# A change to a kernel

A Trainium2 kernel in raw Bass. Each change is traced through the code before it is run; then its result is given, and at the end why.

## The inputs

From the reference program:

~~~python
kernel_name = 'mk_prb_d2_jaxref_r8_f5b2c4'
~~~

The reference program's inputs, by name, type and shape:

~~~text
L0_attn_x: float32 [16, 256, 128]
L0_attn_Wq: float32 [128, 128]
L0_attn_Wk: float32 [128, 128]
L0_attn_Wv: float32 [128, 128]
L0_attn_Wo: float32 [128, 128]
L0_ffn_Wg: float32 [128, 8]
L0_ffn_bg: float32 [8]
L0_ffn_W1: float32 [8, 128, 512]
L0_ffn_b1: float32 [8, 512]
L0_ffn_W2: float32 [8, 512, 128]
L0_ffn_b2: float32 [8, 128]
L1_attn_w_qkv: float32 [128, 384]
L1_attn_w_proj: float32 [128, 128]
L1_attn_b_proj: float32 [128]
L1_ffn_W_r: float32 [128, 128]
L1_ffn_W_k: float32 [128, 128]
L1_ffn_W_v: float32 [128, 128]
L1_ffn_mu_r: float32 [128]
L1_ffn_mu_k: float32 [128]
~~~

## The kernel

This version passes the check below. Parts that the changes do not touch are left out, as marked.

~~~python
import functools
from contextlib import ExitStack
import numpy as np
import concourse.bass as bass
from concourse import mybir
P = 128
D = 128
H, DH = 16, 8
B, T = 16, 256
TOK = B * T
NT = TOK // P
GT = 4
NG = NT // GT
NE, HID, TOPK = 8, 512, 2
# ... lines 15 to 22 left out
for _name, _n in (("ident", P), ("head_mask", P + H), ("cos", 2 * DH), ("sin", 2 * DH), ("first", NE),
# ... lines 24 to 28 left out
def constant_table():
# ... lines 30 to 34 left out
    put("ident", row == col)
# ... lines 36 to 38 left out
    put("head_mask", np.concatenate([row // DH == col // DH, row // DH == np.arange(H)[None, :]], 1))
    put("iota", col + 0 * row)
    half = DH // 2
# ... lines 42 to 44 left out
    for name, a in (("cos", np.concatenate([cos, cos], 1)), ("sin", np.concatenate([sin, -sin], 1))):
        put(name, a.reshape(2, P, DH).transpose(1, 0, 2).reshape(P, -1))
# ... lines 47 to 53 left out
def build(nc, x_in, Wq, Wk, Wv, Wo, Wg, bg, W1, b1, W2, b2, w_qkv, w_proj, b_proj, W_r, W_k, W_v,
# ... lines 55 to 57 left out
    ALU, ACT, AX = mybir.AluOpType, mybir.ActivationFunctionType, mybir.AxisListType
    ds = bass.ds
    st = ExitStack()
    def sbuf(name, shape, dt=f32):
        return st.enter_context(nc.sbuf_tensor(name, shape, dt))
    def sem(name):
        return st.enter_context(nc.semaphore(name))
# ... lines 65 to 67 left out
    def const(name):
        lo, hi = CONSTS[name]
        return cst[:, lo:hi]
    def passing(name):
        lo, hi = CONSTS[name]
        return cq[:, lo - NKEPT:hi - NKEPT]
    ident = const("ident")
# ... lines 75 to 79 left out
    NQ = 3 * D + NE
    DA = D + H
    NW = 2 * D + DA
    qkv = sbuf("qkv", [P, NT * NW])
    qkv3 = qkv[:, :].rearrange("p (n c) -> p n c", c=NW)
# ... lines 85 to 90 left out
    w_in = sbuf("w_in", [P, NQ])
# ... lines 92 to 136 left out
    E9 = DH + 1
    HED = H * E9 * DH
    outer = [sbuf(f"outer{n}", [P, HED])[:, :] for n in range(2)]
    high = [sbuf(f"high{n}", [P, HED], f32r)[:, :] for n in range(3)]
    low = [sbuf(f"low{n}", [P, HED], f32r)[:, :] for n in range(3)]
    def kept(r, p):
        return 2 if r else p
# ... lines 144 to 151 stand in the diff
        return b[:, lo * NT * NE:(lo + n) * NT * NE]
    chosen = phi_all[:, 0:TOPK * (NT + 1) * NE // 2].bitcast(bf16).rearrange("p (k a e) -> p k a e", k=TOPK, e=NE)
    oh = chosen[:, :, 1:, :]
    lg, eqs = (routing(outer[1], n, 1).rearrange("p (a e) -> p a e", e=NE) for n in (2, 3))
    masked, behind = (routing(cq, n, 1).rearrange("p (a e) -> p a e", e=NE) for n in (0, 1))
    prod = routing(cq, 2, 2).rearrange("p (k a e) -> p k a e", k=TOPK, e=NE)
    NPRE = NE * (NT + 1)
# ... lines 159 to 170 left out
    BY_SCALAR = (2, 3, 4, 5)
    def valued(g):
        return sum(n in BY_SCALAR for n in range(g + 1)), sum(n not in BY_SCALAR for n in range(g + 1))
    rden = sbuf("rden", [P, 2 * H])[:, :].rearrange("p (t h) -> p t h", t=2)
    def row(n):
        return r32[:, n, :]
    late = sbuf("late", [P, 2 * D + 2 * P + 2 * H * E9])
# ... lines 178 to 183 stand in the diff
    gate_of_all = yT0[:, 0:NT * NE].rearrange("p (a e) -> p a e", e=NE)
    ps_all = st.enter_context(nc.psum_tensor("banks", [P, 8 * 512], f32))
    ps = [ps_all[:, n * 512:(n + 1) * 512] for n in range(8)]
    consts_in, passing_in, wts_in, late_in = sem("consts_in"), sem("passing_in"), sem("wts_in"), sem("late_in")
    x_loaded = [sem(f"x_loaded{g}") for g in range(NG)]
    w_late_in, w_late_ps, w_late_ready = sem("w_late_in"), sem("w_late_ps"), sem("w_late_ready")
    wT_ps, wT_ready = sem("wT_ps"), sem("wT_ready")
# ... lines 191 to 206 left out
    rope_ready, rot_ready, rot_last, exp_part, phi_parts, phi_ready = (
        sem("rope_ready"), sem("rot_ready"), sem("rot_last"), sem("exp_part"), sem("phi_parts"), sem("phi_ready"))
    xg_in = [sem(f"xg_in{n}") for n in range(NX)]
    w1_in = [sem(f"w1_in{n}") for n in range(NX)]
    w2_in = sem("w2_in")
    xgT_ps, xgT_ready, up_ps, gelu_ready = sem("xgT_ps"), sem("xgT_ready"), sem("up_ps"), sem("gelu_ready")
    down_ps, ye_ready = sem("down_ps"), sem("ye_ready")
    ye_out = [sem(f"ye_out{n}") for n in range(NX)]
    y_filled = sem("y_filled")
    high_ready, low_ready, low_third = sem("high_ready"), sem("low_ready"), sem("low_third")
    outer_ready, cum_ps, cq_ready, sums_ready, y_ready = (
# ... lines 218 to 223 stand in the diff
        return not isinstance(g, int) or g >= n
    def till(g, n):
        return not isinstance(g, int) or g <= n
    def moments(v, layer, g, n):
        for k in range(GT):
            last = nc.vector.bn_stats(stats[n][:, k, :], x_sb[:, ds(g * GT + k, 1), :])
        last.then_inc(ln_stats[layer], 1)
# ... lines 231 to 234 left out
    def deviation(pool, layer, g, n):
        pool.wait_ge(ln_mv[layer], g + 1)
        step = 3 * g - (layer == 0 and g > 0)
        nc.gpsimd.tensor_tensor(ve[n][:, :], mv[n][:, :, 1], eps4[:, :], ALU.add).then_inc(deviation_step[layer], 1)
# ... lines 239 to 243 left out
        nc.gpsimd.tensor_tensor(minus[n][:, :], mv[n][:, :, 0], rstd[n][:, :], ALU.mult).then_inc(deviation_step[layer], 1)
# ... lines 245 to 260 left out
    def normalise_first(v):
        v.wait_ge(deviation_step[0], 2)
        for k in range(GT):
            nc.vector.tensor_scalar(xn[0][:, k, :], x_sb[:, k, :], mv[0][:, k, 0:1], rstd[0][:, k:k + 1],
                                    ALU.subtract, ALU.mult).then_inc(xn_ready[0], 1)
    def keep_warm(n, bank=2):
        for _ in range(n):
            nc.tensor.matmul(ps[bank], zeros_bf[:, :], zeros_bf[:, :].unsqueeze(1).broadcast_to([P, 4, P]),
                             start=True, stop=True)
    def xT_first(pe):
        for h in range(2):
            for t in range(2):
                pe.wait_ge(xn_ready[0], 2 * h + t + 1)
                last = nc.tensor.transpose(ps[h][:, t * P:(t + 1) * P], xn[0][:, 2 * h + t, :], ident)
            last.then_inc(xT_ps, 1)
            keep_warm(1)
    def xT_tensor(pe, g, p):
        pe.wait_ge(xn_ready[0], g + GT)
        pe.wait_ge(xT_ready, max(g, 2))
        for k in range(GT):
            last = nc.tensor.transpose(ps[p][:, k * P:(k + 1) * P], xn[g % NB][:, k, :], ident)
# ... lines 282 to 286 left out
    def values1_half(pe, g, h, p):
# ... lines 288 to 290 left out
        for t in range(2):
            last = nc.tensor.matmul(ps[6 + h][:, t * NV:(t + 1) * NV], xT[p][:, 2 * h + t, :], w_in[:, 2 * D:NQ],
# ... lines 293 to 296 left out
    def queries1_tensor(pe, g, h, p):
        if g * 2 + h >= 3:
            pe.wait_ge(rope_ready, g * 2 + h - 2)
        for t in range(2):
            last = nc.tensor.matmul(qk_bank(g, h)[:, t * 2 * D:(t + 1) * 2 * D], xT[p][:, 2 * h + t, :], w_in[:, 0:2 * D],
                                    start=True, stop=True)
        last.then_inc(qk_ps, 1)
    def xT_first_scalar(act):
        for h in range(2):
            act.wait_ge(xT_ps, h + 1)
            nc.scalar.copy(xT[0][:, 2 * h:2 * h + 2, :].rearrange("p a b -> p (a b)"), ps[h][:, 0:2 * P]
                           ).then_inc(xT_ready, 1)
    def xT_scalar(act, g, p):
# ... lines 310 to 312 left out
        nc.scalar.copy(xT[p][:, :, :].rearrange("p a b -> p (a b)"), ps[p]).then_inc(xT_ready, 1)
    def values1_scalar(act, g, h):
        act.wait_ge(v_ps, g * 2 + h + 1)
        nc.scalar.copy(qkv3[:, ds(g * GT + 2 * h, 2), 2 * D:NQ],
                       ps[6 + h][:, 0:2 * NV].rearrange("p (t c) -> p t c", t=2)).then_inc(v_raw, 1)
    def by_position(name):
        return const(name).rearrange("p (t d) -> p t d", d=DH).unsqueeze(2).broadcast_to([P, 2, 2 * H, DH])
    def rope_products(v, g, h):
        v.wait_ge(qk_ps, g * 2 + h + 1)
        raw = qk_bank(g, h).rearrange("p (t h d) -> p t h d", t=2, d=DH)
        for name, a in (("cos", qkv3), ("sin", qk_exp)):
            last = nc.vector.tensor_tensor(a[:, ds(g * GT + 2 * h, 2), 0:2 * D].rearrange("p t (h d) -> p t h d", d=DH),
                                           raw, by_position(name), ALU.mult)
# ... lines 326 to 332 left out
    def place_biases(act):
        act.wait_ge(bias_rows, 16 * 18)
        nc.scalar.copy(bias[:, :], bias_raw).then_inc(bias_ready, 1)
    def rope_terms(g, f):
        half = DH // 2
        q = qkv3[:, ds(g * GT, GT), 0:2 * D].rearrange("p t (h d) -> p t h d", d=DH)
        e = qk_exp[:, ds(g * GT, GT), :].rearrange("p t (h d) -> p t h d", d=DH)
        return q[:, :, :, f * half:(f + 1) * half], e[:, :, :, (1 - f) * half:(2 - f) * half]
    def rope_sum(pool, g):
        pool.wait_ge(rope_ready, g * 2 + 2)
        for f in range(2):
            a, b = rope_terms(g, f)
            last = nc.gpsimd.tensor_tensor(a, a, b, ALU.add)
        last.then_inc(rot_ready, 1)
    BY_VECTOR = (NG - 2, NG - 1)
    def rope_sum_vector(v, g, f):
        v.wait_ge(rope_ready, g * 2 + 2)
        a, b = rope_terms(g, f)
        nc.vector.tensor_tensor(a, a, b, ALU.add).then_inc(rot_last, 1)
    def exp_relu(act, g):
        if g in BY_VECTOR:
            act.wait_ge(rot_last, 2 * BY_VECTOR.index(g) + 2)
        else:
            act.wait_ge(rot_ready, g + 1)
        nc.scalar.activation(qk_exp[:, ds(g * GT, GT), :], qkv3[:, ds(g * GT, GT), 0:2 * D], ACT.Exp).then_inc(exp_part, 1)
        if g < NG - 1:
            relu(act, g)
    def relu(act, g):
        act.wait_ge(exp_part, g + 1)
        q = qkv3[:, ds(g * GT, GT), 0:2 * D]
# ... lines 363 to 377 left out
    def turns_tensor(pe):
        pe.wait_ge(turn_key, 1)
        pe.wait_ge(v_raw, NG * 2)
        nc.tensor.matmul(ps[6][:, 0:NSP], ones_r[:, :].bitcast(f32), by_turn[:, 0, :], start=True, stop=True
# ... lines 382 to 387 left out
    READY_AT = (20, 25)
    SUMS_AT = tuple(1 + i * 33 // 16 + 2 * sum(i > n for n in READY_AT) for i in range(NT + 2))
# ... lines 390 to 398 left out
    def gather_y(pool, g, n):
        k, i = n // GT, g * GT + n % GT
        if n == 0:
            for m in range(NX):
                pool.wait_ge(ye_out[m], 16 * len(range(m, slots_till(g), NX)))
            pool.wait_ge(phi_ready, 2 * (g + 1))
# ... lines 405 to 413 left out
    def store(sp, base, s, at):
        j, n = slot(base, s), s % NX
        sp.wait_ge(ye_ready, j + 1)
        sp.dma_start(y_dram.rearrange("(s r) d -> s r d", r=P)[ds(at, 1), :, :].rearrange("a r d -> r (a d)"), ye[n][:, :]
# ... lines 418 to 425 left out
    def xg_transpose(pe, base, s):
# ... lines 427 to 430 left out
        batches = sum(at + 2 < j for at in Y_STEP)
        if batches:
            pe.wait_ge(yT_ready, batches)
        nc.tensor.transpose(ps[6][:, 0:P], xg[n][:, :], ident).then_inc(xgT_ps, 1)
    SLOT_BANKS = (4, 7, 3)
    def slot_bank(j):
        return ps[SLOT_BANKS[j % 3]]
    def up(pe, base, s):
# ... lines 439 to 443 left out
        for c in range(NC):
            last = nc.tensor.matmul(slot_bank(j)[:, c * P:(c + 1) * P], w1[n][:, c * P:(c + 1) * P], xgT[p][:, :],
                                    start=True, stop=True)
        last.then_inc(up_ps, 1)
    def down(pe, base, s, e):
        j, p = slot(base, s), s % 2
# ... lines 450 to 455 stand in the diff
                                    start=(c == 0), stop=(c == NC - 1))
        last.then_inc(down_ps, 1)
    def xgT_copy(act, base, s):
        j, p = slot(base, s), s % 2
        act.wait_ge(xgT_ps, j + 1)
        if from_(j, 2):
            act.wait_ge(up_ps, j - 1)
        nc.scalar.copy(xgT[p][:, :], ps[6][:, 0:P]).then_inc(xgT_ready, 1)
    def gelu(act, base, s, e):
        j, p = slot(base, s), s % 2
        act.wait_ge(up_ps, j + 1)
        if from_(j, 2):
            act.wait_ge(down_ps, j - 1)
        for c in range(NC):
            last = nc.scalar.activation(hidT[p][:, c, :], slot_bank(j)[:, c * P:(c + 1) * P], ACT.Gelu_apprx_tanh,
                                        bias=b1T[:, ds(e * NC + c, 1)])
        last.then_inc(gelu_ready, 1)
# ... lines 473 to 478 stand in the diff
    def some(base, s):
        return not isinstance(base, int) or 0 <= base + s < NS
    def expert_tensor(pe, base, s, expert, between=None, batch=None):
        if base + s == -1:
            up(pe, base, s + 1)
        if some(base, s + 2):
# ... lines 485 to 509 left out
    def phi(v, b, p):
        v.wait_ge(phi_parts, b // 2 + 1)
        nc.vector.scalar_tensor_tensor(out=phib[p][:, :, :], in0=qk_exp[:, ds(b * 2, 2), :], scalar=1.0,
                                       in1=qkv3[:, ds(b * 2, 2), 0:2 * D], op0=ALU.min, op1=ALU.add).then_inc(phi_ready, 1)
    def outer_of(r):
        return outer[r].rearrange("p (e h d) -> p e h d", e=E9, d=DH)
    def attn_keys(act, b, r, p):
        act.wait_ge(phi_ready, b + 1)
# ... lines 518 to 522 left out
        nc.scalar.copy(outer_of(r)[:, DH, :, :], phib[p][:, r, D:2 * D].rearrange("p (h d) -> p h d", d=DH)
                       ).then_inc(den_ready, 1)
    def attn_outer(v, b, r, p):
        k = phib[p][:, r, D:2 * D].rearrange("p (h d) -> p h d", d=DH)
        vv = qkv3[:, b * 2 + r, 2 * D:3 * D].rearrange("p (e h) -> p e h", h=H)
# ... lines 528 to 532 left out
        if r == 0:
            v.wait_ge(phi_ready, b + 1)
        nc.vector.tensor_tensor(outer_of(r)[:, 0:DH, :, :],
                                k.unsqueeze(1).broadcast_to([P, DH, H, DH]),
                                vv.unsqueeze(3).broadcast_to([P, DH, H, DH]), ALU.mult).then_inc(outer_ready, 1)
    def attn_high(act, b, r, p):
        i = b * 2 + r
# ... lines 540 to 546 stand in the diff
        n = kept(r, p)
        cols = slice(0, HED if b * 2 + r == 0 else THIRD)
        nc.vector.tensor_tensor(low[n][:, cols], outer[r][:, cols], high[n].bitcast(f32)[:, cols], ALU.subtract
                                ).then_inc(low_ready, 1)
    def attn_low_third(pool, i):
        b, r = i // 2, i % 2
        n = kept(r, b % 2)
        pool.wait_ge(high_ready, i + 1)
        if r == 1 and 1 <= b <= B - 2:
            pool.wait_ge(phi_ready, b + 2)
        pool.wait_ge(low_ready, i + 1)
        pool.wait_ge(cum_ps, i)
# ... lines 559 to 579 stand in the diff
        v.wait_ge(cum_ps, i + 1)
# ... lines 581 to 596 stand in the diff
    def attn_divide(v, b):
        v.wait_ge(rden_ready, b + 1)
        if from_(b, 1):
            v.wait_ge(yT_ps, b)
        nc.vector.scalar_tensor_tensor(out=y_tok.rearrange("p (t h e) -> p t h e", t=2, e=DH),
                                       in0=rden.unsqueeze(3).broadcast_to([P, 2, H, DH]), scalar=1.0 / EPS_DEN,
                                       in1=sums[:, :, :, 0:DH], op0=ALU.min, op1=ALU.mult).then_inc(y_ready, 1)
    def attn_transpose(pe, b):
# ... lines 605 to 607 left out
        if b % 2 == 0:
            nc.tensor.transpose(ps[6][:, 3 * P:4 * P], gate_row[:, b * NGR:(b + 2) * NGR], ident)
        for t in range(2):
            last = nc.tensor.transpose(ps[6][:, P + t * P:P + (t + 1) * P], y_tok[:, t * P:(t + 1) * P], ident)
        last.then_inc(yT_ps, 1)
    def attn_yT(act, b):
# ... lines 614 to 616 left out
        if b % 2 == 0:
            nc.scalar.copy(gT[:, :], ps[6][:, 3 * P:4 * P])
        nc.scalar.copy(yT0, ps[6][:, P:3 * P]).then_inc(yT_ready, 1)
    def attn_tokens_bank(pe):
        nc.tensor.matmul(ps[5][:, 0:2 * D], zeros_bf[:, :], zeros_bf[:, :].unsqueeze(1).broadcast_to([P, 2, P]),
                         start=True, stop=False, skip_group_check=True).then_inc(tokens_bank, 1)
    def attn_tokens(act, b):
# ... lines 624 to 627 left out
        nc.scalar.copy(ps[5][:, 0:2 * D].rearrange("p (t c) -> p t c", t=2), x_sb[:, 2 * b:2 * b + 2, :]
                       ).then_inc(tokens_put, 1)
    def attn_project(pe, b):
# ... lines 631 to 637 left out
        cols = slice(b % 2 * 2 * D, (b % 2 + 1) * 2 * D)
        nc.tensor.matmul(ps[5][:, 0:2 * D], gT[:, :], bias[:, cols], start=False, stop=True,
                         skip_group_check=True).then_inc(o_ps, 1)
    def attn_x(act, b):
        act.wait_ge(o_ps, b + 1)
        nc.scalar.copy(x_sb[:, 2 * b:2 * b + 2, :], ps[5][:, 0:2 * D].rearrange("p (t c) -> p t c", t=2)
                       ).then_inc(x_attn, 1)
    Y_STEP = [SUMS_AT[2 * b + 2] + 1 for b in range(B)]
    def steps(eng, expert_step, even, odd, first=None, second=None, third=None, last=None):
        for j in range(-2, SUMS_AT[-1] + 2):
            if first and j == SUMS_AT[0] - 2:
                first()
            between = None
            if j == SUMS_AT[0] - 2:
                between = second
            elif j == SUMS_AT[0] - 1:
                between = third
            elif j in SUMS_AT:
                between = functools.partial(even, SUMS_AT.index(j))
            elif j - 1 in SUMS_AT:
                between = functools.partial(odd, SUMS_AT.index(j - 1))
            elif last and j == SUMS_AT[NT] - 1:
                between = last
            expert_step(eng, 0, j, between=between, batch=Y_STEP.index(j) if j in Y_STEP else None)
    at = [0]
    def view(n):
        at[0] += n
        return qkv[:, at[0] - n:at[0]]
# ... lines 666 to 671 left out
    v_aug = view(GT * DA).rearrange("p (n c) -> p n c", c=DA)
    kvm = view(2 * DA).rearrange("p (b c) -> p b c", c=DA)
    rcp = view(GT * H).rearrange("p (n h) -> p n h", h=H)
# ... lines 675 to 679 left out
    assert at[0] <= NT * NW
    kv_bank = ps_all[:, 2 * 512:4 * 512].rearrange("p (n c) -> p n c", c=2 * D)
    nd_bank = ps_all[:, 6 * 512:8 * 512].rearrange("p (n c) -> p n c", c=256)
    y_in = [sem(f"y_in{g}") for g in range(NG)]
    x1_part, x1_tile = sem("x1_part"), sem("x1_tile")
    xT2_ps, xT2_ready, mu_x, mixed = sem("xT2_ps"), sem("xT2_ready"), sem("mu_x"), sem("mixed")
    q_ps, kv_ps, r_ps, kf_ps = sem("q_ps"), sem("kv_ps"), sem("r_ps"), sem("kf_ps")
# ... lines 687 to 693 stand in the diff
    out_done = [sem("out_done0"), sem("out_done1")]
    y1_half, yT1_half_ps, yT1_half, pr_half, res_half = (
        sem("y1_half"), sem("yT1_half_ps"), sem("yT1_half"), sem("pr_half"), sem("res_half"))
    pads, rest_last = sem("pads"), sem("rest_last")
    def x1_of(g):
        return x_sb[:, ds(g * GT, GT), :].rearrange("p a c -> p (a c)")
    def combine(v, g, lo=0, hi=GT):
        def part(n, k):
            i = g * GT + n
            return nc.vector.scalar_tensor_tensor(out=x_sb[:, i, :], in0=y_moe[:, i, k, :], scalar=sel[k][:, i:i + 1],
                                                  in1=x_sb[:, i, :], op0=ALU.mult, op1=ALU.add)
# ... lines 705 to 715 left out
    def xT2_transpose(pe, g):
# ... lines 717 to 719 left out
        else:
            pe.wait_ge(cq_ready, NT)
        if from_(g, 3):
            pe.wait_ge(yT1_ready, g - 2)
        for n in range(GT):
            last = nc.tensor.transpose(ps[1][:, n * P:(n + 1) * P], xn[g % NB][:, n, :], ident)
# ... lines 726 to 728 left out
    def xT2_copy(act, g, p):
# ... lines 730 to 733 left out
        nc.scalar.copy(xT2_of(p)[:, :, 1:T + 1], ps[1].rearrange("p (b t) -> p b t", t=T)).then_inc(xT2_ready, 1)
# ... lines 735 to 742 left out
    def mix(v, g, p):
        v.wait_ge(mu_x, g + 1)
        for m in range(2):
            t = mix_t[p][m].rearrange("p (b t) -> p b t", t=T)
            last = nc.vector.scalar_tensor_tensor(out=t, in0=xT2_of(p)[:, :, 0:T], scalar=one_mu[:, m:m + 1],
                                                  in1=t, op0=ALU.mult, op1=ALU.add)
        last.then_inc(mixed, 1)
# ... lines 750 to 756 stand in the diff
        v.wait_ge(qparts, g + 1)
        if from_(g, 1):
            v.wait_ge(nd_ps, g)
        nc.vector.scalar_tensor_tensor(out=phi_q, in0=e_q, scalar=1.0, in1=r_q, op0=ALU.min, op1=ALU.add
                                       ).then_inc(phiq_ready, 1)
    def square_keys(v, g):
        v.wait_ge(relu_ready, g + 1)
        if from_(g, 1):
# ... lines 765 to 771 stand in the diff
                                const("head_mask").unsqueeze(1).broadcast_to([P, 2, DA]), ALU.mult
                                ).then_inc(KV_ready, 1)
    def divide(v, g):
        v.wait_ge(nd_ps, g + 1)
        nc.vector.reciprocal(rcp, nd_bank[:, :, D:DA]).then_inc(rcp_ready, 1)
        v.wait_ge(rcp_ready, g + 1)
        if from_(g, 1):
            v.wait_ge(yT1_ps, g)
        nc.vector.tensor_tensor(y1.rearrange("p (n h d) -> p n h d", h=H, d=DH),
                                nd_bank[:, :, 0:D].rearrange("p n (h d) -> p n h d", d=DH),
                                rcp.unsqueeze(3).broadcast_to([P, GT, H, DH]), ALU.mult).then_inc(y1_ready, 1)
    def ffn(v, g, p):
# ... lines 784 to 787 left out
        nc.vector.scalar_tensor_tensor(out=res[p], in0=tanh_r, scalar=1.0, in1=ps[5], op0=ALU.add, op1=ALU.mult
                                       ).then_inc(ffn_ready, 1)
    def add_x1(pool, g, p):
        pool.wait_ge(ffn_ready, g + 1)
        nc.gpsimd.tensor_tensor(res[p], res[p], x1_of(g), ALU.add).then_inc(rest_ready, 1)
    def finish(v, g, p):
        v.wait_ge(rest_ready, g + 1)
        v.wait_ge(pr_ps, g + 1)
        nc.vector.tensor_tensor(res[p], ps[4], res[p], ALU.add).then_inc(res_ready, 1)
    def k_scalar(act, g):
# ... lines 798 to 804 stand in the diff
    def q_scalar(act, g):
        act.wait_ge(q_ps, g + 1)
        if from_(g, 1):
            act.wait_ge(phiq_ready, g)
        nc.scalar.activation(e_q, ps[7], ACT.Exp)
        nc.scalar.activation(r_q, ps[7], ACT.Relu).then_inc(qparts, 1)
    def yT1_copy(act, g):
# ... lines 812 to 814 left out
        nc.scalar.copy(yT1, ps[1]).then_inc(yT1_ready, 1)
# ... lines 816 to 824 left out
        nc.scalar.activation(tanh_r, ps[4], ACT.Tanh, scale=0.5).then_inc(tanh_ready, 1)
    def kv_tensor(pe, g, p):
# ... lines 827 to 829 left out
        else:
            pe.wait_ge(ye_ready, NS - 2)
            pe.wait_ge(cq_ready, NT)
# ... lines 833 to 836 left out
    def q_tensor(pe, g, p):
        if from_(g, 1):
            pe.wait_ge(y1_ready, g)
# ... lines 840 to 843 left out
    def y1_transpose(pe, g):
        pe.wait_ge(y1_ready, g + 1)
        pe.wait_ge(xT2_ready, min(g + 3, NG) if isinstance(g, int) else g + 3)
        for n in range(GT):
            last = nc.tensor.transpose(ps[1][:, n * P:(n + 1) * P], y1[:, n * P:(n + 1) * P], ident)
# ... lines 849 to 861 left out
    def keys_tensor(pe, g, p):
        if from_(g, 1):
            pe.wait_ge(ffn_ready, g)
        else:
            pe.wait_ge(x_attn, B)
        nc.tensor.matmul(ps[5], wT[:, 2, :], mix_t[p][1], start=True, stop=True).then_inc(kf_ps, 1)
    def project2_tensor(pe, g):
        pe.wait_ge(yT1_ready, g + 1)
        pe.wait_ge(tanh_ready, min(g + 2, NG) if isinstance(g, int) else g + 2)
        nc.tensor.matmul(ps[4], ones_r[:, :], bias[:, BIASP:NBIAS].unsqueeze(1).broadcast_to([P, GT, D]),
                         start=True, stop=False, skip_group_check=True)
        for n in range(GT):
            last = nc.tensor.matmul(ps[4][:, n * P:(n + 1) * P], yT1[:, n * P:(n + 1) * P], wproj[:, :],
                                    start=False, stop=(n == GT - 1), skip_group_check=True)
        last.then_inc(pr_ps, 1)
    def KV_tensor(pe, g):
# ... lines 878 to 884 stand in the diff
                last = nc.tensor.matmul(ps[0][:, b * 256:b * 256 + DA], phi_k[:, n * D:(n + 1) * D],
                                        v_aug[:, n, :], start=(r == 0), stop=(r == 1))
        last.then_inc(KV_ps, 1)
    def values_tensor(pe, g):
        pe.wait_ge(kact_ready, g + 1)
        for n in range(GT):
            last = nc.tensor.matmul(ps[5][:, n * P:(n + 1) * P], k_act[:, n * P:(n + 1) * P], wT[:, 3, :],
# ... lines 892 to 898 stand in the diff
        for n in range(GT):
            last = nc.tensor.matmul(nd_bank[:, n, 0:DA], phi_q[:, n * P:(n + 1) * P], kvm[:, n // 2, :],
                                    start=True, stop=True)
        last.then_inc(nd_ps, 1)
    AHEAD2 = 3
    def group_tensor(pe, g, p):
# ... lines 905 to 908 left out
        if g and till(g, NG - 2):
# ... lines 910 to 922 left out
    def last_tensor(pe):
# ... lines 924 to 933 left out
        for h in range(2):
            pe.wait_ge(y1_half, h + 1)
            for n in range(h * HALF, (h + 1) * HALF):
                last = nc.tensor.transpose(ps[2 * h + 1][:, n * P:(n + 1) * P], y1[:, n * P:(n + 1) * P], ident)
            last.then_inc(yT1_half_ps, 1)
        project2_tensor(pe, g - 1)
        for h in range(2):
            nc.tensor.matmul(out_half(h), ones_r[:, :], bias[:, BIASP:NBIAS].unsqueeze(1).broadcast_to([P, HALF, D]),
# ... lines 942 to 949 left out
    def last_scalar(act):
# ... lines 951 to 957 left out
        for h in range(2):
            act.wait_ge(yT1_half_ps, h + 1)
            nc.scalar.copy(yT1_last[:, h * HALF * P:(h + 1) * HALF * P], ps[2 * h + 1][:, h * HALF * P:(h + 1) * HALF * P]
                           ).then_inc(yT1_half, 1)
    def last_vector(v):
# ... lines 963 to 967 left out
        v.wait_ge(nd_ps, g + 1)
        nc.vector.reciprocal(rcp, nd_bank[:, :, D:DA]).then_inc(rcp_ready, 1)
        v.wait_ge(rcp_ready, g + 1)
        v.wait_ge(yT1_ps, g)
        for h in range(2):
            tiles = slice(h * HALF, (h + 1) * HALF)
            nc.vector.tensor_tensor(y1[:, h * HALF * P:(h + 1) * HALF * P].rearrange("p (n h d) -> p n h d", h=H, d=DH),
                                    nd_bank[:, tiles, 0:D].rearrange("p n (h d) -> p n h d", d=DH),
                                    rcp[:, tiles, :].unsqueeze(3).broadcast_to([P, HALF, H, DH]), ALU.mult
# ... lines 977 to 979 left out
        nc.vector.tensor_tensor(res[p], res[p], x1_of(g), ALU.add).then_inc(rest_last, 1)
        finish(v, g - 1, 1 - p)
        v.wait_ge(rest_last, 1)
        for h in range(2):
            half = res[p][:, h * HALF * P:(h + 1) * HALF * P]
            v.wait_ge(pr_half, h + 1)
            nc.vector.tensor_tensor(half, out_half(h), half, ALU.add).then_inc(res_half, 1)
    def group_vector(v, g, p):
# ... lines 988 to 996 left out
        if till(g, NG - 2):
# ... lines 998 to 1004 left out
    def group_scalar(act, g, p):
# ... lines 1006 to 1008 left out
        if till(g, NG - 2):
# ... lines 1010 to 1013 left out
        if till(g, NG - 2):
            mu_scalar(act, g + 1, 1 - p)
        if till(g, NG - 3):
            normalise(act, 1, g + 2)
    def group_pool(pool, g, p):
        if till(g, NG - 2):
# ... lines 1020 to 1038 left out
    with nc.Block() as block:
        @block.sync
        def _(sp):
# ... lines 1042 to 1051 left out
            sp.dma_start(cq[:, 0:NCONST - NKEPT], consts[:, NKEPT:]).then_inc(passing_in, 16)
            for g in range(5, NG):
                load_x(g)
            for n, w in enumerate((Wo, W_r, W_k, W_v)):
                sp.dma_start(w_raw[:, 3 + n, :], w).then_inc(w_late_in, 16)
            sp.dma_start(w_raw[0:NE * NC, 7, :], b1.rearrange("e (c p) -> (e c) p", p=P)).then_inc(w_late_in, 16)
            sp.dma_start(bg_sb[:, :], bg.rearrange("(a e) -> a e", a=1).broadcast_to([P, NE])).then_inc(bias_in, 16)
# ... lines 1059 to 1067 left out
            def spread_biases(lo, hi):
                for n in range(lo, hi):
                    for q in range(4):
                        at = (4 * n + q) * NE
                        sp.dma_start(bias_raw[at:at + NE, n * D:(n + 1) * D].rearrange("e (p c) -> e p c", c=NE),
# ... lines 1073 to 1080 left out
            for g in range(2, NG):
# ... lines 1082 to 1087 left out
                if g == 6:
                    spread_biases(2, 4)
                    for n in range(2):
                        at = 2 * NE * n
                        sp.dma_start(bias_raw[at:at + 1, BIASP:NBIAS].rearrange("a (p c) -> a p c", c=1),
# ... lines 1093 to 1128 left out
        def _(act):
            act.dma_start(cst[:, :], consts[:, 0:NKEPT]).then_inc(consts_in, 16)
            for n, w in enumerate((Wq, Wk, Wv)):
                act.dma_start(w_raw[:, n, :], w).then_inc(wts_in, 16)
            act.dma_start(w_in[:, 3 * D:NQ], Wg).then_inc(wts_in, 16)
            act.wait_ge(wT_ps, 1)
            nc.scalar.copy(w_in[:, 0:2 * D], ps[4][:, 0:2 * P])
            nc.scalar.copy(w_in[:, 2 * D:3 * D].rearrange("p (e h) -> p h e", h=H),
                           ps[4][:, 2 * P:3 * P].rearrange("p (h e) -> p h e", e=DH)).then_inc(wT_ready, 1)
            xT_first_scalar(act)
            normalise(act, 0, 1)
            for g in range(NG):
                for h in range(2):
                    values1_scalar(act, g, h)
                if g == 1:
                    act.wait_ge(passing_in, 16)
                    nc.scalar.copy(ones_bf[:, :], passing("ones"))
                    nc.scalar.copy(tri_bf[:, :], passing("tri_excl"))
                if g == 2:
                    nc.scalar.copy(tri_r[:, :], passing("tri_incl"))
                    nc.scalar.copy(ones_r[:, :], passing("ones"))
                if g == 3:
                    nc.scalar.copy(token[:, :, :].rearrange("p g n -> p (g n)"), passing("token"))
                    nc.scalar.copy(row_mat[:, :], const("row_no").broadcast_to([P, P]))
                if g == 4:
                    nc.scalar.copy(row_no2[:, :, :], passing("iota").unsqueeze(2).broadcast_to([P, P, 2])
# ... lines 1155 to 1161 left out
            nc.scalar.copy(wT[:, 0:3, :].rearrange("p a b -> p (a b)"), ps[0][:, 0:3 * P])
            nc.scalar.activation(wT[:, 3, :], ps[0][:, 3 * P:4 * P], ACT.Copy, scale=0.5)
            nc.scalar.copy(b1T[:, :], ps[1][:, 0:NE * NC]).then_inc(w_late_ready, 1)
# ... lines 1165 to 1168 left out
            nc.scalar.copy(slot_no2[:, :, :], ps[7][:, 0:NSP].unsqueeze(2).broadcast_to([P, NSP, 2])
                           ).then_inc(slot_no_ready, 1)
            for g in BY_SCALAR:
# ... lines 1172 to 1175 left out
                for k in range(GT):
                    at = slice(k // 2, N8 // 2, GT // 2)
                    last = nc.scalar.activation(hot_val[g % NHOT][:, at, 0:n, k % 2], hot_hi[g % NHOT][:, at, 0:n, k % 2],
                                                ACT.Copy, scale=const("token_by_tile")[:, g * GT + k:g * GT + k + 1])
# ... lines 1180 to 1186 left out
            def even(i):
# ... lines 1188 to 1196 left out
            def odd(i):
# ... lines 1198 to 1216 left out
            def third():
                attn_high(act, 0, 1, 0)
            steps(act, lambda act, base, s, between=None, batch=None: expert_scalar(act, base, s, expert, between, batch),
                  even, odd,
                  first=first, second=second, third=third, last=last)
# ... lines 1222 to 1224 left out
        def _(pool):
# ... lines 1226 to 1243 left out
            for j in range(NS):
                if j + AHEAD < NS:
                    gather(pool, j + AHEAD)
                if j in SUMS_AT[0:NT - 1]:
                    attn_low_third(pool, SUMS_AT.index(j) + 1)
                for q, at in enumerate(Y_AT):
                    if j == at:
                        gathers_y(pool, q, 1)
                for g in range(2):
                    if j == SUMS_AT[READY_AT[g]] + 7:
# ... lines 1254 to 1257 left out
        def _(pe):
# ... lines 1259 to 1262 left out
            for n in range(3):
                last = nc.tensor.transpose(ps[4][:, n * P:(n + 1) * P], w_raw[:, n, :], ident)
# ... lines 1265 to 1281 left out
            for n in range(4):
                nc.tensor.transpose(ps[0][:, n * P:(n + 1) * P], w_raw[:, 3 + n, :], ident)
            nc.tensor.transpose(ps[1][:, 0:NE * NC], w_raw[0:NE * NC, 7, :], ident[0:NE * NC, 0:NE * NC]
# ... lines 1285 to 1305 left out
            pe.wait_ge(late_in, 16 * 2)
            pe.wait_ge(idx_ready, 2)
            expert = expert_of(pe)
            def even(i):
                if i >= 3 and i % 2:
                    attn_project(pe, i // 2 - 1)
                if i == NT:
                    kv_tensor(pe, 0, 0)
                if i < NT:
                    attn_cumsum(pe, i // 2, i % 2, i // 2 % 2)
            def odd(i):
                if i == NT:
                    xT2_transpose(pe, 1)
            def last():
                xT2_transpose(pe, 0)
            steps(pe, lambda pe, base, s, between=None, batch=None: expert_tensor(pe, base, s, expert, between, batch),
                  even, odd, last=last)
            groups(pe, group_tensor)
            last_tensor(pe)
        @block.vector
        def _(v):
            TT, TS, RED = nc.vector.tensor_tensor, nc.vector.tensor_scalar, nc.vector.tensor_reduce
            nc.vector.memset(zeros_bf[:, :], 0.0).then_inc(zeros_ready, 1)
            nc.vector.memset(bias_raw, 0.0).then_inc(zeros_ready, 1)
            nc.vector.memset(keep, 1.0).then_inc(route, 1)
            v.wait_ge(route, 1)
            nc.vector.memset(keep.rearrange("p (e a) -> p e a", e=NE)[:, :, 0:1], 0.0).then_inc(route, 1)
# ... lines 1333 to 1343 left out
            def choose():
                def per_tile(a):
                    return a.unsqueeze(2).broadcast_to([P, NT, NE])
                def per_expert(a):
                    return a.unsqueeze(1).broadcast_to([P, NT, NE])
                v.wait_ge(v_raw, NT // 2)
                v.wait_ge(bias_in, 16 * 5)
                TT(lg, qkv3[:, :, 3 * D:NQ], per_expert(bg_sb[:, :]), ALU.add).then_inc(logits_read, 1)
                v.wait_ge(logits_read, 1)
                cur, less = lg, behind
                for k in range(TOPK):
                    best, at = row(k), row(2)
                    done(RED(best, cur, AX.X, ALU.max))
                    done(TT(less, cur, per_tile(best), ALU.subtract))
                    done(nc.vector.scalar_tensor_tensor(out=eqs, in0=less, scalar=0.0,
                                                        in1=per_expert(const("first")), op0=ALU.is_equal, op1=ALU.mult))
                    done(RED(at, eqs, AX.X, ALU.max))
                    TT(oh[:, k, :, :], per_expert(const("first")), per_tile(at), ALU.is_equal).then_inc(rank_in, 1)
                    if k == 0:
                        v.wait_ge(rank_in, 1)
                        done(nc.vector.scalar_tensor_tensor(out=masked, in0=oh[:, 0, :, :], scalar=-BIG,
                                                            in1=behind, op0=ALU.mult, op1=ALU.add))
# ... lines 1366 to 1379 left out
            TS(one_mu[:, :], mu[:, :], -1.0, 1.0, ALU.mult, ALU.add)
# ... lines 1381 to 1383 left out
            done(nc.vector.tensor_tensor_scan(pre, keep, counts, 0.0, ALU.mult, ALU.add))
            by_expert = pre.rearrange("p (e a) -> p e a", e=NE)
            done(TS(e8i[:, 0, :], by_expert[:, :, NT], float(P - 1), None, ALU.add))
            done(TS(e8i[:, 1, :], e8i[:, 0, :], 7, None, ALU.logical_shift_right))
            ends = e8[:, 0, :]
            done(nc.vector.tensor_tensor_scan(ends, e8[:, 1, :], e8i[:, 1, :], 0.0, ALU.mult, ALU.add))
            done(TT(e8[:, 1, :], ends, e8i[:, 1, :], ALU.subtract))
            nc.vector.scalar_tensor_tensor(out=places, in0=e8[:, 1, :].unsqueeze(1).broadcast_to([P, NT + 1, NE]),
                                           scalar=float(P), in1=by_expert.rearrange("p e a -> p a e"),
                                           op0=ALU.mult, op1=ALU.add).then_inc(places_ready, 1)
            v.wait_ge(places_ready, 1)
            v.wait_ge(rank_ps, 1)
            done(TT(place_of_all, tile_ranks, places[:, 0:NT, :], ALU.add))
            done(TT(prod, place_of_all.unsqueeze(1).broadcast_to([P, TOPK, NT, NE]), oh, ALU.mult))
            with nc.allow_low_precision(reason="whole numbers below 2 ** 14"):
                done(RED(ranki[:, 0, :, :], prod, AX.X, ALU.add))
# ... lines 1400 to 1404 left out
            done(TT(e8[:, 2, :], const("row_no").broadcast_to([P, NE]), ends, ALU.is_ge))
            TS(opened[:, :, :], places[:, GT:NT + 1:GT, :], const("rows_in_front"), None, ALU.is_le)
            done(RED(slot_col[:, :], e8[:, 2, :], AX.X, ALU.add))
            RED(turn[:, 1:2], opened[:, :, :], AX.XY, ALU.add)
# ... lines 1409 to 1411 left out
            done(nc.vector.scalar_tensor_tensor(out=turn[:, 2:3], in0=turn[:, 0:1], scalar=-float(NG * P),
                                                in1=const("row_no"), op0=ALU.mult, op1=ALU.add))
            done(nc.vector.scalar_tensor_tensor(out=turn[:, 3:4], in0=turn[:, 1:2], scalar=float(P), in1=turn[:, 2:3],
                                                op0=ALU.mult, op1=ALU.add))
            TS(by_turn[:, 0, :], ident[:, 0:NSP], turn[:, 3:4], None, ALU.mult).then_inc(turn_key, 1)
# ... lines 1417 to 1422 left out
            def hot(o, numbers, n, at):
                return TT(o, numbers[:, 0:n, :].unsqueeze(1).broadcast_to([P, N8 // 2, n, 2]), pairs(at, n), ALU.is_equal)
            def pairs(a, n):
                return a.rearrange("p (j t) -> p j t", t=2).unsqueeze(2).broadcast_to([P, N8 // 2, n, 2])
# ... lines 1427 to 1440 left out
            done(RED(turn[:, 4:5], by_turn[:, 1, :], AX.X, ALU.add))
# ... lines 1442 to 1450 left out
            for g in range(NG):
                if g not in BY_SCALAR:
# ... lines 1453 to 1456 left out
                    TT(hot_val[g % NHOT][:, :, 0:n, :], hot_hi[g % NHOT][:, :, 0:n, :], pairs(token[:, g, :], n), ALU.mult
# ... lines 1458 to 1466 left out
            TS(slot_tok[:, :], ps[2][:, 0:NS], float(TOK // 2), None, ALU.add).then_inc(idx_ready, 1)
# ... lines 1468 to 1473 left out
            both = TT(oh[:, 0, :, :], oh[:, 0, :, :], oh[:, 1, :, :], ALU.add)
# ... lines 1475 to 1477 left out
            RED(row(5), masked, AX.X, ALU.add)
            v.wait_ge(route, n_route[0])
            v.wait_ge(bias_ready, 1)
            done(TT(gate_of_all, masked, oh[:, 0, :, :], ALU.mult))
            def gates():
                done(nc.vector.reciprocal(row(8), row(5)))
                done(TT(row(7), row(6), row(8), ALU.mult))
                done(nc.vector.scalar_tensor_tensor(out=row(9), in0=row(8), scalar=EPS_GATE, in1=row(7), op0=ALU.add, op1=ALU.add))
                done(nc.vector.reciprocal(row(3), row(9)))
                TT(sel[0][:, :], row(8), row(3), ALU.mult)
                done(TT(sel[1][:, :], row(7), row(3), ALU.mult))
                done(TT(gate_of_all, gate_of_all, sel[0][:, :].unsqueeze(2).broadcast_to([P, NT, NE]), ALU.mult))
            def split_gates():
                whole = gate_of_all.unsqueeze(2).broadcast_to([P, NT, 2, NE])
                done(nc.vector.tensor_copy(gate_parts[:, :, :, 0, :], whole))
                TT(gate_parts[:, :, :, 1, :], whole, gate_parts[:, :, :, 0, :].bitcast(f32), ALU.subtract
                   ).then_inc(gates_split, 1)
            def tile(b, r, p):
                i = b * 2 + r
# ... lines 1497 to 1502 stand in the diff
                    attn_divide(v, b)
                if till(b, B - 2):
                    attn_low(v, b + 1, r, 1 - p)
                if r == 1 and till(b, B - 3):
                    phi(v, b + 2, p)
            for b in range(2):
                phi(v, b, b)
            for r in range(2):
                attn_outer(v, 0, r, 0)
            gates()
            attn_low(v, 0, 0, 0)
            split_gates()
            attn_low(v, 0, 1, 0)
            for b in range(B):
                for r in range(2):
                    tile(b, r, b % 2)
                    if 2 * b + r in READY_AT:
                        g = READY_AT.index(2 * b + r)
                        combine(v, g)
                        x1_moments(v, g)
                if b == B - 2:
                    for p in range(2):
                        nc.vector.memset(xT2_of(p)[:, :, 0:1], 0.0).then_inc(pads, 1)
                    nc.vector.memset(v_aug[:, :, D:DA], 1.0).then_inc(pads, 1)
# ... lines 1527 to 1535 left out
def kernel(**inputs):
# ... lines 1537 to 1546 left out
    out = nc.dram_tensor("out_0", (B, T, D), mybir.dt.float32, kind="ExternalOutput").ap()
# ... lines 1548 to 1550 left out
~~~

## The check

Each version is built for the chip and then run in the instruction-level simulator with its race detector on. The run must end, and the outputs must be finite and agree with the reference within bounds. A version can fail by a data race, a semaphore race, a deadlock, NaN or inf, wrong values, a read of memory that it has not written, or a refusal by the build. The simulator fills memory that was never written with NaN and refuses most reads of bytes that still belong to an earlier tile. The race detector takes semaphore waits and drains, with what follows from them, as order. Queue order serves between TensorE's matmuls and transposes, except in the row-tile case below; on another engine it does not order a compute instruction's write after an earlier compute instruction's read, whatever the distance. It also counts as data races, when nothing orders them, two engines on one PSUM bank and 32-partition quadrant, reads included; two matmuls from different row tiles of one tiling mode into one bank and quadrant; and two Pool instructions in which different Q7 cores both read or both write the same 16 partitions, the cores being counted from each operand's start partition. A wait on an engine's compute instruction covers its earlier compute instructions. Most reads of SBUF or PSUM bytes last written under another tensor's name are refused, padding included.

## Change 1, to the kernel above

~~~diff
--- before.py
+++ after.py
@@ -144,8 +144,9 @@
     w_raw = outer[0][:, 0:8 * P].rearrange("p (n c) -> p n c", c=P)
     tri_r = sbuf("tri_r", [P, P], f32r)
     ones_r = sbuf("ones_r", [P, P], f32r)
-    cq = sbuf("cq", [P, HED])[:, :]
-    cq4 = cq.rearrange("p (e h d) -> p e h d", e=E9, d=DH)
+    DK = DH + 1
+    cq = sbuf("cq", [P, E9 * H * DK])[:, :]
+    cq4 = cq.rearrange("p (e h d) -> p e h d", e=E9, d=DK)
     phi_all = sbuf("phi", [P, 2 * 2 * 2 * D])
     phib = [phi_all[:, p * 4 * D:(p + 1) * 4 * D].rearrange("p (t c) -> p t c", t=2) for p in range(2)]
     def routing(b, lo, n):
@@ -178,6 +179,8 @@
     y_tok, yT0 = late[:, 0:2 * D], late[:, 2 * D:2 * D + 2 * P]
     sums = late[:, 2 * D + 2 * P:].rearrange("p (t h e) -> p t h e", t=2, e=E9)
     gT = sbuf("gT", [P, P], f32r)
+    KV0 = w_in[:, 0:DA]
+    qT = w_in[:, DA:DA + P]
     bias_raw = late[:, 0:NBIAS]
     gate_row = xn_all[:, 2:4, :, :].rearrange("p n c f -> p (n c f)")
     gate_parts = gate_row.bitcast(f32r).rearrange("p (a c s e) -> p a c s e", a=NT, c=2, s=2)
@@ -218,6 +221,7 @@
         sem("outer_ready"), sem("cum_ps"), sem("cq_ready"), sem("sums_ready"), sem("y_ready"))
     rden_ready, yT_ps, yT_ready, o_ps, x_attn = (
         sem("rden_ready"), sem("yT_ps"), sem("yT_ready"), sem("o_ps"), sem("x_attn"))
+    KV_ps, KV_ready, qT_ready, rest_put = sem("KV_ps"), sem("KV_ready"), sem("qT_ready"), sem("rest_put")
     tokens_put, tokens_bank, den_ready = sem("tokens_put"), sem("tokens_bank"), sem("den_ready")
     ITS = NG // 2
     def from_(g, n):
@@ -450,6 +454,7 @@
         pe.wait_ge(gelu_ready, j + 1)
         if not from_(j, 1):
             pe.wait_ge(w2_in, 16 * NE)
+        attn_beside(pe, j, slot_bank(j))
         y = slot_bank(j)[:, 0:D]
         for c in range(NC):
             last = nc.tensor.matmul(y, hidT[p][:, c, :], w2_sb[:, ds(e * NC + c, 1), :],
@@ -473,6 +478,7 @@
     def out_copy(act, base, s):
         j, n = slot(base, s), s % NX
         act.wait_ge(down_ps, j + 1)
+        attn_beside_scalar(act, j, slot_bank(j))
         if from_(j, NX):
             act.wait_ge(ye_out[n], (base // NX + s // NX) * 16)
         nc.scalar.copy(ye[n][:, :], slot_bank(j)[:, 0:D]).then_inc(ye_ready, 1)
@@ -540,7 +546,7 @@
         act.wait_ge(outer_ready, i + 1)
         act.wait_ge(den_ready, i + 1)
         if from_(b, 2 - r):
-            act.wait_ge(cum_ps, b * 2 - (0 if r else 2))
+            act.wait_ge(cum_ps, b * 2 - (0 if r else 3))
         nc.scalar.copy(high[kept(r, p)], outer[r]).then_inc(high_ready, 1)
     def attn_low(v, b, r, p):
         v.wait_ge(high_ready, b * 2 + r + 1)
@@ -559,21 +565,58 @@
         nc.gpsimd.tensor_tensor(low[n][:, THIRD:HED], outer[r][:, THIRD:HED], high[n].bitcast(f32)[:, THIRD:HED],
                                 ALU.subtract).then_inc(low_third, 1)
     NBANK, EB = 3, E9 // 3
+    NEXT = 512 + H
+    first_sums = ps_all[:, EB * D:EB * D + DA]
     THIRD = 2 * EB * D
+    def attn_KV(pe, b):
+        pe.wait_ge(phi_ready, b + 1)
+        k = phib[b % 2][:, 0, D:2 * D]
+        nc.tensor.matmul(first_sums[:, 0:D], k, qkv3[:, 2 * b, 2 * D:3 * D], start=True, stop=True)
+        nc.tensor.matmul(first_sums[:, D:DA], k, ones_r[:, 0:H].bitcast(f32), start=True, stop=True).then_inc(KV_ps, 1)
+    def attn_mask_KV(v, b):
+        v.wait_ge(KV_ps, b + 1)
+        nc.vector.tensor_tensor(KV0.rearrange("p (e h) -> p e h", h=H), first_sums.rearrange("p (e h) -> p e h", h=H),
+                                const("head_mask")[:, P:P + H].unsqueeze(1).broadcast_to([P, E9, H]), ALU.mult
+                                ).then_inc(KV_ready, 1)
+    QT_AT = [0] + [SUMS_AT[2 * b - 1] for b in range(1, B)]
+    REST_AT = [SUMS_AT[0] + 1] + [SUMS_AT[2 * b] for b in range(1, B)]
+    def attn_beside(pe, j, bank):
+        if j in QT_AT:
+            b = QT_AT.index(j)
+            pe.wait_ge(phi_ready, b + 1)
+            nc.tensor.transpose(bank[:, D:2 * D], phib[b % 2][:, 1, 0:D], ident)
+        if j in REST_AT:
+            b = REST_AT.index(j)
+            pe.wait_ge(KV_ready, b + 1)
+            pe.wait_ge(qT_ready, b + 1)
+            nc.tensor.matmul(bank[:, D:D + DA], qT, KV0, start=True, stop=True)
+    def attn_beside_scalar(act, j, bank):
+        if j in QT_AT:
+            nc.scalar.copy(qT, bank[:, D:2 * D]).then_inc(qT_ready, 1)
+        if j in REST_AT:
+            b = REST_AT.index(j)
+            if b >= 1:
+                act.wait_ge(sums_ready, 2 * b)
+            nc.scalar.copy(cq4[:, :, :, DH], bank[:, D:D + DA].rearrange("p (e h) -> p e h", h=H)).then_inc(rest_put, 1)
     def attn_cumsum(pe, b, r, p):
         i = b * 2 + r
         if from_(i, 1):
             pe.wait_ge(cq_ready, i)
         pe.wait_ge(low_ready, i + 1)
-        parts = [(tri_r, kept(r, p))] + ([(ones_r, kept(0, p))] if r else [])
+        at = kept(r, p)
+        if i >= 1:
+            pe.wait_ge(KV_ready, 1 + i // 2)
+        if i == 0:
+            attn_KV(pe, 0)
+        if r == 1 and till(b, B - 2):
+            attn_KV(pe, b + 1)
         for n in range(NBANK):
             cols = slice(n * EB * D, (n + 1) * EB * D)
-            o = ps[n][:, 0:EB * D]
+            o = ps_all[:, n * NEXT:n * NEXT + EB * D]
             if n == NBANK - 1 and i >= 1:
                 pe.wait_ge(low_third, i)
-            for m, (w, at) in enumerate(parts):
-                nc.tensor.matmul(o, w[:, :], high[at][:, cols], start=(m == 0), stop=False)
-                last = nc.tensor.matmul(o, w[:, :], low[at][:, cols], start=False, stop=(m == len(parts) - 1))
+            nc.tensor.matmul(o, tri_r[:, :], high[at][:, cols], start=True, stop=False)
+            last = nc.tensor.matmul(o, tri_r[:, :], low[at][:, cols], start=False, stop=True)
         last.then_inc(cum_ps, 1)
     def attn_apply(v, b, r, p):
         i = b * 2 + r
@@ -581,16 +624,19 @@
         if from_(i, 1):
             v.wait_ge(sums_ready, i)
         q = phib[p][:, r, 0:D]
-        cum = ps_all[:, 0:NBANK * 512].rearrange("p (n c) -> p n c", n=NBANK)[:, :, 0:EB * D]
-        nc.vector.tensor_tensor(cq.rearrange("p (n e c) -> p n e c", n=NBANK, c=D),
-                                cum.rearrange("p n (e c) -> p n e c", c=D),
-                                q.unsqueeze(1).unsqueeze(1).broadcast_to([P, NBANK, EB, D]), ALU.mult
-                                ).then_inc(cq_ready, 1)
+        cum = ps_all[:, 0:NBANK * NEXT].rearrange("p (n c) -> p n c", n=NBANK)[:, :, 0:EB * D]
+        nc.vector.tensor_tensor(cq.rearrange("p (n e h d) -> p n e h d", n=NBANK, h=H, d=DK)[:, :, :, :, 0:DH],
+                                cum.rearrange("p n (e h d) -> p n e h d", h=H, d=DH),
+                                q.rearrange("p (h d) -> p h d", d=DH).unsqueeze(1).unsqueeze(1)
+                                .broadcast_to([P, NBANK, EB, H, DH]), ALU.mult).then_inc(cq_ready, 1)
     def attn_sums(v, i, r):
         v.wait_ge(cq_ready, i + 1)
         if i >= 2 and r == 0:
             v.wait_ge(y_ready, i // 2)
-        nc.vector.tensor_reduce(sums[:, r, :, :].rearrange("p h e -> p e h"), cq4, AX.X, ALU.add).then_inc(sums_ready, 1)
+        if r == 1:
+            v.wait_ge(rest_put, i // 2 + 1)
+        nc.vector.tensor_reduce(sums[:, r, :, :].rearrange("p h e -> p e h"), cq4[:, :, :, 0:DK if r else DH], AX.X, ALU.add
+                                ).then_inc(sums_ready, 1)
     def attn_reciprocal(v, b):
         v.wait_ge(sums_ready, 2 * b + 2)
         nc.vector.reciprocal(rden, sums[:, :, :, DH]).then_inc(rden_ready, 1)
@@ -687,7 +733,7 @@
     qparts, kparts, v_ready = sem("qparts"), sem("kparts"), sem("v_ready")
     phiq_ready, phik_ready, kact_ready = sem("phiq_ready"), sem("phik_ready"), sem("kact_ready")
     relu_ready = sem("relu_ready")
-    KV_ps, KV_ready, nd_ps, rcp_ready, y1_ready = sem("KV_ps"), sem("KV_ready"), sem("nd_ps"), sem("rcp_ready"), sem("y1_ready")
+    nd_ps, rcp_ready, y1_ready = sem("nd_ps"), sem("rcp_ready"), sem("y1_ready")
     yT1_ps, yT1_ready = sem("yT1_ps"), sem("yT1_ready")
     tanh_ready, vf_ps, pr_ps = sem("tanh_ready"), sem("vf_ps"), sem("pr_ps")
     ffn_ready, rest_ready, res_ready = sem("ffn_ready"), sem("rest_ready"), sem("res_ready")
@@ -750,7 +796,7 @@
     def phi_k_vector(v, g):
         v.wait_ge(kparts, g + 1)
         if from_(g, 1):
-            v.wait_ge(KV_ps, g)
+            v.wait_ge(KV_ps, B + g)
         nc.vector.scalar_tensor_tensor(out=phi_k, in0=e_k, scalar=1.0, in1=r_k, op0=ALU.min, op1=ALU.add
                                        ).then_inc(phik_ready, 1)
     def phi_q_vector(v, g):
@@ -765,7 +811,7 @@
             v.wait_ge(vf_ps, g)
         nc.vector.tensor_tensor(k_act, k_relu, k_relu, ALU.mult).then_inc(kact_ready, 1)
     def mask_KV(v, g):
-        v.wait_ge(KV_ps, g + 1)
+        v.wait_ge(KV_ps, B + g + 1)
         if from_(g, 1):
             v.wait_ge(nd_ps, g)
         nc.vector.tensor_tensor(kvm, ps[0].rearrange("p (b c) -> p b c", b=2)[:, :, 0:DA],
@@ -798,7 +844,7 @@
         act.wait_ge(kv_ps, g + 1)
         if from_(g, 1):
             act.wait_ge(phik_ready, g)
-            act.wait_ge(KV_ps, g)
+            act.wait_ge(KV_ps, B + g)
         nc.scalar.activation(e_k.rearrange("p (n c) -> p n c", c=D), kv_bank[:, :, 0:D], ACT.Exp)
         nc.scalar.activation(r_k.rearrange("p (n c) -> p n c", c=D), kv_bank[:, :, 0:D], ACT.Relu).then_inc(kparts, 1)
         nc.scalar.copy(v_aug[:, :, 0:D], kv_bank[:, :, D:2 * D]).then_inc(v_ready, 1)
@@ -878,7 +924,7 @@
         pe.wait_ge(phik_ready, g + 1)
         pe.wait_ge(v_ready, g + 1)
         if from_(g, 1):
-            pe.wait_ge(KV_ready, g)
+            pe.wait_ge(KV_ready, B + g)
         for b in range(2):
             for r in range(2):
                 n = 2 * b + r
@@ -892,7 +938,7 @@
                                     start=True, stop=True)
         last.then_inc(vf_ps, 1)
     def nd_tensor(pe, g):
-        pe.wait_ge(KV_ready, g + 1)
+        pe.wait_ge(KV_ready, B + g + 1)
         pe.wait_ge(phiq_ready, g + 1)
         if from_(g, 1):
             pe.wait_ge(y1_ready, g)
@@ -1497,6 +1543,10 @@
                 attn_apply(v, b, r, p)
                 if till(b, B - 2):
                     attn_outer(v, b + 1, r, 1 - p)
+                if i == 0:
+                    attn_mask_KV(v, 0)
+                if r == 1 and till(b, B - 2):
+                    attn_mask_KV(v, b + 1)
                 attn_sums(v, i, r)
                 if r == 1:
                     attn_reciprocal(v, b)
~~~

### Trace

1. Hunks in order.
- `cq` grows from 1152 to 9·16·9 = 1296 columns (DK = 9); `cq4` gets a ninth d entry.
- `KV0` and `qT` are views of `w_in`: columns 0:144 and 144:272 of 392.
- Semaphores `KV_ps` and `KV_ready` move earlier; `qT_ready` and `rest_put` are new.
- `down` and `out_copy` call `attn_beside` and `attn_beside_scalar` on the slot bank.
- `attn_high` waits `cum_ps` 2b-3 instead of 2b-2 for r = 0.
- New `attn_KV`, `attn_mask_KV`, `QT_AT`, `REST_AT`; `attn_cumsum` drops the `ones_r` part and places its outputs at stride `NEXT` = 528.
- `attn_apply` writes `cq` with d = 9; `attn_sums` waits `rest_put` and reduces 9 entries for r = 1.
- Later `KV_ps`/`KV_ready` waits gain +B.
- `tile` calls `attn_mask_KV`.

2. PSUM addresses. EB·D = 384, so `first_sums` is columns 384:528. The first matmul writes 384:512, bank 0; the second 512:528, bank 1 columns 0:16. Cumsum outputs are 0:384, 528:912 and 1056:1440, inside banks 0, 1 and 2. No matmul crosses a bank, and no column is shared with `first_sums`. Does the cumsum's `start=True` destroy `first_sums`? The Trainium skill's PSUM page says that flag clears written bits over the bank and not data; the `first_sums` groups are single closed matmuls, so the values remain.

3. Bank conflict of VectorE reading `first_sums` against TensorE.
- i = 0: `attn_KV(0)`, then cumsum 0. Vector's `attn_apply` waits `cum_ps` 1, and `attn_mask_KV(0)` follows it. Cumsum 1 waits `KV_ready` 1 and `cq_ready` 1.
- i = 1: `attn_KV(1)` is issued after those waits; mask 1 follows apply 1, which waits `cum_ps` 2. Cumsum 2 waits `KV_ready` 1 + 1 = 2.
- i = 15 (b = 7): waits `KV_ready` 8, issues KV(8); the mask raises 9; i = 16 waits 9.
- i = 31: till(15, 14) is false, no KV; it waits 16, given by the mask in tile 29.

The waits close both banks. `xT2_transpose` on bank 1 is behind `cq_ready` NT, past the last mask.

4. `KV0` overwritten too early? `attn_mask_KV(b+1)` precedes `attn_sums` in tile (b,1), so `rest_put` does not protect it. It waits `KV_ps` b+2, raised at cumsum 2b+1, step SUMS_AT[2b+1]. The reader, the rest matmul of b, sits in `down` at REST_AT[b] = SUMS_AT[2b], or 2 for b = 0. SUMS_AT begins 1, 3, 5, 7, so those steps come earlier on TensorE: 2 < 3, 5 < 7. The wait covers it.

5. `qT` overwritten too early? `QT_AT` = 0, 3, 7, ...; `REST_AT` = 2, 5, 9, .... The copy for b = 1 at j = 3 waits `down_ps` 4, and TensorE's rest matmul at j = 2 is earlier. Rest b waits `qT_ready` b+1, from the out copy at least two slots before. The sets do not meet, so the banks' columns D:2D and D:D+144 never carry both.

6. Slot bank. `attn_beside` follows `pe.wait_ge(gelu_ready, j + 1)`, so the bank's up outputs have been read. ScalarE reads after `down_ps` j+1, which covers the beside instruction issued before. `ye_ready` rises after the beside copy, so a next user keyed on it is also behind that copy. The wait before bank reuse is in left-out lines 439 to 443.

7. `phib` lifetime. `attn_KV(b+1)` waits `phi_ready` b+2; phi(b+1) ran in tile (b-1,1), or up front. phi(b+2) overwrites `phib[b%2]` at the end of tile (b,1), after `attn_sums` waited `rest_put` b+1, which lies behind the qT transpose and the rest matmul. KV(b) was already waited for by its mask. Closed.

8. `w_in` reuse. All projections read it earlier on TensorE; KV0's writer waits `KV_ps`, qT's writer waits `down_ps`. Both cover the older matmuls. Both regions are written under `w_in` before their reads.

9. Ninth column of `cq`. At b = 0 ScalarE writes it without a `sums_ready` wait, where routing scratch and constants once lived. Its `down_ps` 3 follows the rest matmul, which waited `KV_ready` 1, after apply 0 and all VectorE routing. For b ≥ 1, `sums_ready` 2b puts it after reduce 2b-1. Apply and the r = 0 reduce touch only d 0:8, disjoint elements. The r = 1 reduce waits `rest_put` b+1. No stale element enters.

10. Mathematics. Values are stored (e h), so `first_sums` is 8·16 value columns plus 16 ones columns, (e h) with e = 9. `const("head_mask")[:, P:P + H]` is row // 8 == h. qT.T @ KV0 gives, per token of the odd tile, the full contribution of the even tile; the reduce adds it to the triangular part, denominator e = 8 included. That replaces the old `ones_r` term.

11. `attn_high` r = 0. `high[p]` is now read only by cumsum 2(b-2) = 2b-4, so `cum_ps` 2b-3 suffices. Cumsum 2b-4 had itself waited for `low_ready` and `low_third`, covering VectorE's and Pool's reads of `high[p]`. For r = 1 the count is unchanged.

12. Deadlock. Rest b needs mask b, after cumsum 2b-1 at an earlier step; the out copy waits sums 2b-1, whose `rest_put` b came at SUMS_AT[2b-2]. Divide b-1 waits transposes at SUMS_AT[2b-2]+1, earlier. Near READY_AT 20, SUMS_AT[20..22] = 42, 46, 48: rest 11 at step 48 needs tile 21, which follows combine 0; cumsum 22 at step 48 needed the same tile. No cycle appears; the exact order inside a step is left out.

13. Counts later. `attn_KV` runs once plus 15 times = 16 = B, masks likewise. Waits B+g, B+g+1 match; each semaphore has one incrementing engine.

14. Operand legality. `attn_apply` now names four free dimensions, while the Trainium skill's page on VectorE operands gives tensor_tensor three 3-D patterns. Does it fit? The output's (n e h) steps 432, 144, 9 merge to one of 144 by 9, then d. The cum merges to 3 by 384. The q operand merges to 3 by 3 repeats of 128. Each fits in three dimensions once merged; whether the builder merges is not shown. Each VectorE instruction has only one PSUM input. `cq` grows by 576 bytes.

15. Weighing: no order or value fault was found. The riskiest new access is the mask's read of banks 0 and 1 beside the cumsum, closed by `pe.wait_ge(KV_ready, 1 + i // 2)`. The remaining doubt is the dimension count in `attn_apply`, then left-out step order. A pass is forecast.

Verdict before the run: it passes the check (chance of passing: 73 in 100).

### Result

The version passed the check. It also gave the right result on a Trainium2 chip.

## Why change 1 passed

A near version failed with a data race:

~~~text
PsumBankConflict: PSUM bank conflict (core 0): DVE READ(banks) and the earlier PE WRITE(banks) both use PSUM bank 0, partitions 0-31, and nothing orders them: the earlier instruction is PE instruction #297 and engine DVE is only synchronized with PE instructions through #285.
Prior Instruction I-6350 :  PE Matmult out=[dt.float32@banks_set:[[4096, 128], [1, 384]]] in=[dt.float32r@low0_set:[[1152, 128], [1, 384]], dt.float32r@tri_r_set:[[128, 128], [1, 128]]] start_tensor_calc=False stop_tensor_calc=True tile_size=(128, 128) tile_position=(0, 0) 
[cut]
~~~

From that version to this one:

~~~diff
--- before.py
+++ after.py
@@ -605,6 +605,8 @@
         pe.wait_ge(low_ready, i + 1)
         at = kept(r, p)
-        if r == 0 and b >= 1:
-            pe.wait_ge(KV_ready, b + 1)
+        if i >= 1:
+            pe.wait_ge(KV_ready, 1 + i // 2)
+        if i == 0:
+            attn_KV(pe, 0)
         if r == 1 and till(b, B - 2):
             attn_KV(pe, b + 1)
@@ -1358,6 +1360,4 @@
                 if i < NT:
                     attn_cumsum(pe, i // 2, i % 2, i // 2 % 2)
-            def third():
-                attn_KV(pe, 0)
             def odd(i):
                 if i == NT:
@@ -1366,5 +1366,5 @@
                 xT2_transpose(pe, 0)
             steps(pe, lambda pe, base, s, between=None, batch=None: expert_tensor(pe, base, s, expert, between, batch),
-                  even, odd, third=third, last=last)
+                  even, odd, last=last)
             groups(pe, group_tensor)
             last_tensor(pe)
@@ -1544,7 +1544,9 @@
                 if till(b, B - 2):
                     attn_outer(v, b + 1, r, 1 - p)
-                attn_sums(v, i, r)
+                if i == 0:
+                    attn_mask_KV(v, 0)
                 if r == 1 and till(b, B - 2):
                     attn_mask_KV(v, b + 1)
+                attn_sums(v, i, r)
                 if r == 1:
                     attn_reciprocal(v, b)
@@ -1562,5 +1564,4 @@
             split_gates()
             attn_low(v, 0, 1, 0)
-            attn_mask_KV(v, 0)
             for b in range(B):
                 for r in range(2):
~~~

The riskiest place is `attn_mask_KV`: VectorE reads `first_sums`, columns 384:528, in banks 0 and 1 while TensorE's cumsum writes columns 0:384 of bank 0. Columns are disjoint, but the rule is bank by quadrant. It comes from the check's text, the message and the PSUM skill page, which agree.

The near version issued `attn_KV(pe, 0)` in `third`, one step before cumsum 0, and `attn_mask_KV(v, 0)` before the tile loop. Its `KV_ready` wait needed `b >= 1`, so cumsum 0 waited for no mask. The message's write, `low0` with `tri_r` into columns 0:384, fits an even-b, r = 0 cumsum. Its reader is likely mask 0, since `attn_apply` waits `cum_ps`. Being synchronized only through #285, with the write at #297, fits a wait on `KV_ps` alone.

Here `attn_KV(pe, 0)` stands inside cumsum 0, ahead of its matmuls. Mask 0 follows `attn_apply`, whose `v.wait_ge(cum_ps, i + 1)` covers cumsum 0. Cumsum 1 then waits `pe.wait_ge(KV_ready, 1 + i // 2)` = 1. For later b, KV(b+1) goes in at cumsum 2b+1, its mask follows apply 2b+1, and cumsum 2b+2 waits `KV_ready` b+2. Each mask therefore reads between two cumsums.

The trace in hindsight. The forecast was right. Step 3 decided it: mask 0 follows apply 0, which waits `cum_ps` 1, and cumsum 1 waits `KV_ready` 1; its counts at i = 15, 16 and 31 recount to 8, 9 and 16. Step 12 is off by one at b = 1: it puts `rest_put` 1 at SUMS_AT[0] = 1, while `REST_AT[0]` is 2, still ahead of the copy at step 5. Step 15 credits the `KV_ready` wait alone; cumsum 0 has none, and its pair rests on the apply wait that step 3 gives. Step 6 leaves bank reuse to left-out lines 439 to 443, step 12 leaves the order inside a step, and step 14 leaves the merging of four free dimensions. The pass settles these for the build and simulator, and the right result on the chip is its own evidence.

To carry over. When a change puts a small result into the unused columns of a PSUM bank that another engine keeps filling, check that the reader is ordered with the matmuls before and after it on that bank and quadrant, the first trip included.
